# A change to a kernel

A Trainium2 kernel in raw Bass. Each change is traced through the code before it is run; then its result is given, and at the end why.

## The inputs

From the reference program:

~~~python
kernel_name = 'mk_prb_d1_jaxref_r8_18a394'
~~~

The reference program's inputs, by name, type and shape:

~~~text
L0_attn_x: float32 [8, 512, 128]
L0_attn_c_attn_w: float32 [384, 128]
L0_attn_c_attn_b: float32 [384]
L0_attn_q2l_w: float32 [32, 8]
L0_attn_q2l_b: float32 [32]
L0_attn_kv2l_w: float32 [32, 8]
L0_attn_kv2l_b: float32 [32]
L0_attn_l2o_w: float32 [8, 32]
L0_attn_l2o_b: float32 [8]
L0_attn_wqk_w: float32 [32, 32]
L0_attn_wqk_b: float32 [32]
L0_attn_cproj_w: float32 [128, 128]
L0_attn_cproj_b: float32 [128]
L0_ffn_router_w: float32 [7, 128]
L0_ffn_routing_bias: float32 [7]
L0_ffn_sw1: float32 [352, 128]
L0_ffn_sw2: float32 [128, 352]
L0_ffn_sw3: float32 [352, 128]
L0_ffn_ew1: float32 [7, 352, 128]
L0_ffn_ew2: float32 [7, 128, 352]
L0_ffn_ew3: float32 [7, 352, 128]
~~~

## The kernel

This version passes the check below. Parts that the changes do not touch are left out, as marked.

~~~python
import numpy as np
import concourse.bass as bass
from concourse import mybir
from contextlib import ExitStack
F32 = mybir.dt.float32
F32R = mybir.dt.float32r
BF16 = mybir.dt.bfloat16
I32 = mybir.dt.int32
U32 = mybir.dt.uint32
ALU = mybir.AluOpType
ACT = mybir.ActivationFunctionType
AX = mybir.AxisListType
B, T, C = 8, 512, 128
H = 16
HD = C // H
L = 32
I = 352
E = 7
P = 128
N = B * T
NT = N // P
HG = P // L
G_PER_PAIR = H // HG
PAIRS = B // 2
PT = 2 * T
QT = T // P
STEPS = PAIRS * H
GROUPS = STEPS // HG
SLOTS = 5
SBANKS = 3
KROWS = 3 * L
SROWS = KROWS + 2
VW = HD + 1
# ... lines 34 to 36 left out
IC = [P, P, I - 2 * P]
TC = 512
TT = TC // P
CHUNKS = N // TC
CW = C + 2
YRING = 4
ETILES = NT + E - 1
ETABLE = ETILES + 2
MASKED = -3.0e38
SCALE = float(L) ** -0.5
FIRST, LAST = -3, STEPS + 4
# ... lines 48 to 50 left out
TENSOR_ORDER = ('SSTSTTTSSTSTSTST', 'SSSTTTSTSTTSSSTT')
# ... lines 52 to 60 left out
XW = ETABLE // XL
KH, KL, QH, QL = range(4)
XRING = 4
ORDER = list(range(XRING, CHUNKS)) + list(range(XRING))
def columns(**widths):
    at, out = 0, {}
# ... lines 67 to 74 left out
LATE, LATE_W = columns(cosr=T, sinr=T, mask=T, wqk=P, wqk_b=1, lat_b=4)
def packed(table, width, **parts):
    out = np.zeros((P, width), np.float32)
    for name, where in table.items():
        part = np.asarray(parts[name], np.float32)
        out[:, where] = part.reshape(P, -1)
    return out
def key_tile(b, slot):
    return slot if b == 0 else QT - 1 - slot
def prob_at(b, j):
    return (j if b == 0 else QT - 1 - j), (0 if 2 * PW[j] < PCOLS else PCOLS - PW[j])
def shape_constants():
# ... lines 87 to 91 left out
    mask = np.zeros((P, T), np.float32)
# ... lines 93 to 96 left out
    return {
# ... lines 98 to 101 left out
        "cosr": np.tile(cos, (HG, 1)).astype(np.float32),
        "sinr": np.tile(sin * sign, (HG, 1)).astype(np.float32),
# ... lines 104 to 109 left out
def build(nc, d, out):
    ctx = ExitStack()
    with ctx:
        def keep(name, shape, dt):
            return ctx.enter_context(nc.sbuf_tensor(name, shape, dt))
        def sem(name):
            return ctx.enter_context(nc.semaphore(name))
        def under(*parts):
            with ExitStack() as below:
                return [below.enter_context(nc.sbuf_tensor(*part)) for part in parts]
        bank = [ctx.enter_context(nc.psum_tensor(f"bank{i}", [P, 512], F32)) for i in range(8)]
        latent = nc.dram_tensor("latent", [2, 2, C, N], F32, kind="Internal").ap()
        sorted_x = nc.dram_tensor("sorted_x", [ETABLE * P, CW], F32, kind="Internal").ap()
        early = keep("early", [P, EARLY_W], F32)
        tile_expert = keep("tile_expert", [P, ETABLE], I32)
        const_row = keep("const_row", [P, C], F32)
        w13H, = under(("w13H", [C, E, 2 * I], F32R))
        dkq = keep("dkq", [P, 4, 2, PT], F32R)
        attn_stack = ExitStack()
        with attn_stack:
            def sb(name, shape, dt):
                return attn_stack.enter_context(nc.sbuf_tensor(name, shape, dt))
            late = sb("late", [P, LATE_W], F32)
            wout = sb("wout", [C, C], F32)
            wl2 = sb("wl2", [KROWS, 4, P], F32R)
            v_all = sb("v_all", [P, NT, VB, VW], F32)
            w13, w2 = under(("w13", [C, E, 2 * I], F32), ("w2", [P, E, 3, C], F32))
# ... lines 137 to 156 stand in the diff
        rstd = sb("rstd", [P, NT], F32)
        shift = sb("shift", [P, NT], F32)
        fold = sb("fold", [P, FOLD_W], F32)
        shared = sb("shared", [P, SHARED_W], F32)
        wl2_raw = sb("wl2_raw", [KROWS, 4, P], F32)
# ... lines 162 to 174 left out
        hT = sb("hT", [P, 2, 3, TC], F32)
# ... lines 176 to 187 left out
        before, cnt, nt_e, end_e, off_e = (sb(name, [P, E], F32) for name in ("before", "cnt", "nt_e", "end_e",
                                                                             "off_e"))
        tot = pr
        tk1, tk2, tq1, tq2 = (dkq[:, kind, 1, :].bitcast(F32) for kind in range(4))
# ... lines 192 to 203 left out
        cosr, sinr, wqk = late[:, LATE["cosr"]], late[:, LATE["sinr"]], late[:, LATE["wqk"]]
        wqk_b, lat_b = late[:, LATE["wqk_b"]], late[:, LATE["lat_b"]]
# ... lines 206 to 220 left out
        xc_high, xc_low = sem("xc_high"), sem("xc_low")
        qk_ready, qk_high, qk_low = sem("qk_ready"), sem("qk_high"), sem("qk_low")
        latent_out, stk_set = sem("latent_out"), [sem(f"stk_set{G}") for G in range(3)]
        fb_ready, fb_used = sem("fb_ready"), sem("fb_used")
        k0_added, k0_high, k0_low = sem("k0_added"), sem("k0_high"), sem("k0_low")
        q0_added, q0_ready, q0_high, q0_full, q0_low = (sem("q0_added"), sem("q0_ready"), sem("q0_high"),
                                                        sem("q0_full"), sem("q0_low"))
# ... lines 228 to 232 left out
        row_sorted = sem("row_sorted")
        VG = 3
        HALVES = (range(NT // 2, NT), range(NT // 2))
# ... lines 236 to 241 stand in the diff
        X3 = d["x"].rearrange("(t p) c -> p t c", p=P)
        with nc.Block() as block:
            @block.sync
            def _(sp):
                for s, i in enumerate(ORDER):
                    if s >= XRING:
                        sp.wait_ge(xn_ready, TT * (s - XRING + 1))
                        sp.wait_ge(stats_ready, s - XRING + 1)
                    sp.dma_start(x[:, i % XRING, :, :], X3[:, TT * i:TT * (i + 1), :]).then_inc(x_in[i], 16)
                    if s == XRING - 1:
                        sp.dma_start(shared[:], d["shared"]).then_inc(shared_in, 16)
                sp.dma_start(wl2_raw[:], d["wl2"]).then_inc(wl2_in, 16)
                sp.dma_start(late[:], d["late"]).then_inc(late_in, 16)
                def store_base(c):
                    sp.wait_ge(so_added, c + 1)
                    sp.dma_start(out[TC * c:TC * (c + 1), :].rearrange("(t p) c -> p t c", p=P),
                                 x[:, c % XRING, :, :]).then_inc(base_out[c % XRING], 16)
                def reload(c):
                    sp.wait_ge(base_out[c % XRING], 16)
                    sp.dma_start(x[:, c % XRING, :, :], X3[:, TT * c:TT * (c + 1), :]).then_inc(x_again[c % XRING], 16)
                for c in range(CHUNKS):
                    cols = slice(TC * c, TC * (c + 1))
                    sp.wait_ge(qk_high, 2 * c + 2)
                    sp.wait_ge(qk_low, 2 * c + 2)
                    if c == 2:
                        sp.wait_ge(latent_out, 64)
# ... lines 268 to 270 left out
                    if c in (2, 5):
                        G = (2, 5).index(c)
                        for r, hl in enumerate((0, 0, 1)):
                            sp.dma_start(stk[L * r:L * (r + 1), G, :, :].bitcast(F32),
                                         latent[hl, :, L * G:L * (G + 1), 0:PT].rearrange("k i n -> i k n")
                                         ).then_inc(stk_set[G], 16)
                    if c == CHUNKS - 1:
                        sp.wait_ge(fb_ready, len(PIECES))
                        for r, hl in enumerate((0, 0, 1)):
                            sp.dma_start(stk[L * r:L * (r + 1), 0, :, :].bitcast(F32),
                                         latent[hl, :, 2 * L:3 * L, 0:PT].rearrange("k i n -> i k n")
                                         ).then_inc(stk_set[2], 16)
                    if c:
# ... lines 284 to 289 stand in the diff
                for G in range(3):
                    sp.wait_ge(stk_set[G], 48)
            @block.gpsimd
            def _(pool):
# ... lines 294 to 298 left out
                for i in range(ETABLE // 4):
                    pool.dma_start(sorted_x[4 * P * i:4 * P * (i + 1), :].rearrange("(p a) c -> p a c", p=P),
# ... lines 301 to 308 left out
                def add_halves(t1, t2, f, used, added):
                    half = slice(T * f, T * (f + 1))
                    pool.wait_ge(fb_used, used)
                    nc.gpsimd.tensor_tensor(t1[:, half], t1[:, half], t2[:, half], ALU.add).then_inc(added, 1)
# ... lines 313 to 338 left out
            def _(act):
# ... lines 340 to 424 left out
            def _(pe):
# ... lines 426 to 432 left out
                def values(s):
                    for j in groups_of(s):
# ... lines 435 to 437 left out
                        for k, t in enumerate(VGROUPS[j]):
                            w = VB * HD
                            last = nc.tensor.matmul(VBK[j % 2][:, w * k:w * (k + 1)], xnT[:, P * t:P * (t + 1)], wvr,
                                                    start=True, stop=True, skip_group_check=True)
                        last.then_inc(v_ready, 1)
                def fold_heads():
                    pe.wait_ge(fold_in, 16)
                    for g in range(G_PER_PAIR):
                        last = nc.tensor.matmul(FB[:, 0:C], oproj[:, g, :], kvT[:, g, :], start=(g == 0),
                                                stop=(g == G_PER_PAIR - 1), skip_group_check=True)
                    last.then_inc(m1_ready, 1)
                def fold_bias():
                    pe.wait_ge(m1_copied, 1)
                    for g in range(G_PER_PAIR):
                        last = nc.tensor.matmul(FB[:, C:C + 1], oproj[:, g, :], kvb, start=(g == 0),
# ... lines 453 to 478 left out
                def latents(c):
                    for k in range(2):
                        if c:
                            pe.wait_ge(qk_low, 2 * (c - 1) + k + 1)
                        split_product(QB[k][:], wq1H[:, k, :], wq1L[:, k, :], xcH[:, c % 2, :], xcL[:, c % 2, :]
                                      ).then_inc(qk_ready, 1)
                def shared_hidden(c, k):
                    u = 3 * c + k
                    if u >= 2:
                        pe.wait_ge(sh_gate, u - 1)
                    for half in range(2):
                        cols = slice(half * I + P * k, half * I + P * k + IC[k])
                        last = split_product(HB[2 * (u % 2) + half][0:IC[k], :], w13sH[:, cols], w13sL[:, cols],
                                             xcH[:, c % 2, :], xcL[:, c % 2, :])
                    last.then_inc(sh_ready, 1)
                def project(c, place):
                    if (c, place) not in PROJECT:
                        return
                    n = PROJECT[c, place]
                    k, f, ab = PIECES[n]
                    if n == 0:
                        pe.wait_ge(stk_set[0], 48)
                        pe.wait_ge(wl_low, 1)
                        pe.wait_ge(pos_ready, 1)
                    else:
# ... lines 504 to 509 stand in the diff
                    if f:
                        pe.wait_ge(q0_full, f)
# ... lines 512 to 522 stand in the diff
                def prefix():
                    pe.wait_ge(onehot_ready, 1)
                    pe.wait_ge(const_copied, 1)
# ... lines 526 to 530 left out
                pe.wait_ge(xt_copied, CHUNKS)
                pe.wait_ge(v_copied, len(VGROUPS))
                for c in range(CHUNKS):
                    pe.wait_ge(xc_low, c + 1)
                    latents(c)
                    project(c, 0)
                    if c == 0:
                        pe.wait_ge(ws_low, 1)
                    shared_hidden(c, 0)
# ... lines 540 to 554 stand in the diff
                def norm_stats(s):
                    i = ORDER[s]
                    dve.wait_ge(x_in[i], 16)
                    for t in range(TT * i, TT * (i + 1)):
                        last = nc.vector.bn_stats(stats[:, t, :], x[:, i % XRING, t % TT, :])
                    last.then_inc(stats_ready, 1)
                    dve.wait_ge(stats_ready, s + 1)
                    for t in range(TT * i, TT * (i + 1)):
                        last = nc.vector.bn_aggr(mv[:, t, :], stats[:, t, :])
                    last.then_inc(mean_ready, 1)
                    dve.wait_ge(mean_ready, s + 1)
                    nc.vector.tensor_scalar(sd[:, TT * i:TT * (i + 1)], mv[:, TT * i:TT * (i + 1), 1], 1e-5, None,
                                            ALU.add).then_inc(var_ready, 1)
                def inverse(s):
# ... lines 569 to 572 left out
                    nc.vector.scalar_tensor_tensor(shift[:, cols], mv[:, cols, 0], -1.0, rstd[:, cols], ALU.mult,
                                                   ALU.mult).then_inc(rstd_ready, 1)
# ... lines 575 to 702 left out
                def latent_low(c):
                    for k in range(2):
                        dve.wait_ge(qk_high, 2 * c + k + 1)
                        nc.vector.scalar_tensor_tensor(qkL[:, k, :], QB[k][:], b1[:, k:k + 1],
                                                       qkH[:, k, :].bitcast(F32), ALU.add, ALU.subtract
                                                       ).then_inc(qk_low, 1)
                def shared_gate(c, k):
                    u = 3 * c + k
                    dve.wait_ge(sh_silu, u + 1)
                    if c >= 2:
                        dve.wait_ge(so_ready, c - 1)
                    nc.vector.tensor_tensor(hT[0:IC[k], c % 2, k, :], h1[0:IC[k], u % 2, :],
                                            HB[2 * (u % 2) + 1][0:IC[k], :], ALU.mult).then_inc(sh_gate, 1)
                def rope(c, place):
                    if (c, place) not in PROJECT:
                        return
                    n = PROJECT[c, place]
                    k, f, ab = PIECES[n]
                    half = slice(T * f, T * (f + 1))
                    if n == 0:
                        dve.wait_ge(late_in, 16)
                    dve.wait_ge(fb_ready, n + 1)
                    nc.vector.scalar_tensor_tensor(((tq1, tq2), (tk1, tk2))[k][ab][:, half], FB[:],
                                                   lat_b[:, 2 * k + ab:2 * k + ab + 1], (cosr, sinr)[ab],
                                                   ALU.add, ALU.mult).then_inc(fb_used, 1)
                def shared_add(c):
                    dve.wait_ge(so_ready, c + 1)
                    if c >= XRING:
# ... lines 731 to 739 stand in the diff
                    if c + 1 < CHUNKS:
                        low(c + 1)
                    latent_low(c)
# ... lines 743 to 748 stand in the diff
                    route(c, 2)
                    shared_gate(c, 2)
                    rope(c, 2)
# ... lines 752 to 764 stand in the diff
    yn = sb("yn", [P, 2, 2 * QT, C], F32)
    yT = sb("yT", [C, QT * P], F32)
    xres = sb("xres", [P, 2 * QT, C], F32)
    scratch = sb("scratch", [P, 2, T], BF16)
    mx = sb("mx", [P, 2, 2 * QT], F32)
    mxT = sb("mxT", [2 * QT, 2, 2, P], F32R)
    rz = sb("rz", [P, 2 * QT, 2], F32)
# ... lines 772 to 782 left out
    cosr, sinr, mask = late[:, LATE["cosr"]], late[:, LATE["sinr"]], late[:, LATE["mask"]]
    wqk, wqk_b, lat_b = late[:, LATE["wqk"]], late[:, LATE["wqk_b"]], late[:, LATE["lat_b"]]
    S = bank[0:SBANKS]
# ... lines 786 to 799 stand in the diff
    st_ready, exp_done, cut_done, pv_done = sem("st_ready"), sem("exp_done"), sem("cut_done"), sem("pv_done")
    y_copied, z_ready, rz_ready, z_used = sem("y_copied"), sem("z_ready"), sem("rz_ready"), sem("z_used")
# ... lines 802 to 812 left out
    XT, YE, GT = bank[4], bank[5], bank[6:8]
# ... lines 814 to 825 left out
    def turn_part(n):
        pair, part = (n - 20) // H, (n - 20) % H
# ... lines 828 to 836 left out
    with nc.Block() as block:
        @block.sync
        def _(sp):
            def fill(m):
                g, h, slot = m // HG, m % HG, m % SLOTS
                if h == 0 and g:
                    sp.wait_ge(kl_ready, 2 * g)
                    sp.wait_ge(qh_ready, 2 * g)
                    sp.wait_ge(ql_ready, 2 * g)
                if m >= SLOTS:
                    sp.wait_ge(st_ready, 8 * (m - SLOTS) + 8)
                rows = slice(L * h, L * (h + 1))
                for r, parts in enumerate((slice(KH, QH + 1, 2), slice(KH, QL + 1, 3), slice(KL, QH + 1))):
                    sp.dma_start(KQ[L * r:L * (r + 1), :, slot, :].bitcast(F32),
# ... lines 851 to 857 stand in the diff
                    sp.wait_ge(mxT_copied, m + 1)
                    for hl in range(2):
                        sp.dma_start(KQ[KROWS + hl:KROWS + hl + 1, 1, m % SLOTS, :].bitcast(F32),
                                     mxT[:, m % 2, hl, :].bitcast(F32)).then_inc(mx_in[m % 2], 16)
                m = n + 4
                if 0 <= m < STEPS:
                    fill(m)
            for half in range(2):
                sp.wait_ge(o_added, 2 * (PAIRS - 1) + half + 1)
                rows = slice(PT * (PAIRS - 1) + T * half, PT * (PAIRS - 1) + T * (half + 1))
                sp.dma_start(out[rows, :].rearrange("(p t) c -> p t c", t=QT),
                             xres[:, QT * half:QT * (half + 1), :]).then_inc(mixed_out, 16)
        @block.gpsimd
        def _(pool):
            def add_k(G, f):
                half = slice(T * f, T * (f + 1))
                pool.wait_ge(pa_used, 8 * (G - 1) + 2 * f + 2)
                nc.gpsimd.tensor_tensor(tk1[:, half], tk1[:, half], tk2[:, half], ALU.add).then_inc(k_added, 1)
            def add_q(G, f):
                half = slice(T * f, T * (f + 1))
                pool.wait_ge(pa_used, 8 * (G - 1) + 4 + 2 * f + 2)
                nc.gpsimd.tensor_tensor(tq1[:, half], tq1[:, half], tq2[:, half], ALU.add).then_inc(q_added, 1)
# ... lines 880 to 884 left out
            def low_q(G, f):
                half = slice(T * f, T * (f + 1))
                pool.wait_ge(qf_ready, 2 * (G - 1) + f + 1)
                nc.gpsimd.tensor_tensor(dkq[:, QL, G % 2, half], tq2[:, half], dkq[:, QH, G % 2, half].bitcast(F32),
                                        ALU.subtract).then_inc(ql_ready, 1)
            WORK = {(0, 0): (add_q, 1, 1),
# ... lines 891 to 894 left out
                    (2, 0): (add_k, 0, 1),
                    (3, -1): (add_q, 0, 0),
# ... lines 897 to 909 stand in the diff
                for slot in range(QT):
                    if 0 <= n < STEPS:
                        pool.wait_ge(exp_done, 8 * n + 2 * slot + 2)
                        step = min(PW[slot], PCOLS - PW[slot])
                        diag = prob[:, n % 4, slot, 0:2 * step].rearrange("p (b k) -> p b k", b=2)[:, :, 0:P]
                        nc.gpsimd.affine_select(out=diag, in_=diag, compare_op=ALU.is_ge, fill=0.0, base=0,
                                                pattern=[[0, 2], [1, P]], channel_multiplier=-1
                                                ).then_inc(cut_done, 1)
                    turn(n, slot)
            pool.wait_ge(mixed_out, 16 * (PAIRS + 1))
            for t in range(ETILES):
# ... lines 921 to 924 left out
                pool.indirect_dma_start(out, bass.IndirectOffsetOnAxis(token[:, t:t + 1], 0), ye[:, t % YRING, :],
                                        None, compute_op=ALU.add).then_inc(scattered[t % 2], 16)
# ... lines 927 to 929 left out
        def _(act):
            def high_k(G, f):
                half = slice(T * f, T * (f + 1))
                act.wait_ge(k_added, 2 * (G - 1) + f + 1)
                if G >= 2 and f == 0:
                    for m in range(HG * (G - 2), HG * (G - 1)):
                        act.wait_ge(filled[m % SLOTS], 48 * (m // SLOTS + 1))
                nc.scalar.copy(dkq[:, KH, G % 2, half], tk1[:, half]).then_inc(kh_ready, 1)
# ... lines 938 to 950 left out
            def high_q(G, f):
                half = slice(T * f, T * (f + 1))
                act.wait_ge(wq_ready, 2 * (G - 1) + f + 1)
                nc.scalar.activation(dkq[:, QH, G % 2, half], M[:], ACT.Identity, bias=wqk_b).then_inc(qh_ready, 1)
            def full_q(G, f):
                half = slice(T * f, T * (f + 1))
                nc.scalar.activation(tq2[:, half], M[:], ACT.Identity, bias=wqk_b).then_inc(qf_ready, 1)
# ... lines 958 to 973 left out
            def load_w13(es):
                if es.start == 0:
                    act.wait_ge(pa_ready, 8 * GROUPS - 8)
                    act.wait_ge(kl_ready, 2 * GROUPS - 2)
                    act.wait_ge(wq_ready, 2 * GROUPS - 2)
# ... lines 979 to 994 stand in the diff
                    load_latents(G + 1, part)
                if n in ROWS_AT:
                    load_rows(ROWS_AT[n])
                if n in W13_AT:
                    load_w13(slice(*W13_AT[n]))
                if n == W2_AT:
                    act.dma_start(w2[:], d["w2"]).then_inc(w2_in, 16)
                if n in (STEPS, STEPS + 2):
                    copy_xT((n - STEPS) // 2)
                if n % H == 8 and 0 <= n - H < STEPS:
                    pair = n // H - 1
                    act.wait_ge(o_added, 2 * pair + 2)
                    act.dma_start(out[PT * pair:PT * (pair + 1), :].rearrange("(f p t) c -> p f (t c)", f=2, t=QT),
# ... lines 1008 to 1013 left out
                for i in range(9):
# ... lines 1015 to 1040 left out
                    if i < 8 and 0 <= n < STEPS:
# ... lines 1042 to 1045 left out
                        cell, at = prob_at(b, j)
# ... lines 1047 to 1062 left out
        def _(pe):
# ... lines 1064 to 1069 left out
            def value_round(pair, j, first, final):
                batches, head = 2 * pair // H, 2 * pair % H
                if first:
                    if pair:
                        pe.wait_ge(y_copied, pair)
                    else:
                        pe.wait_ge(y_clear, 1)
                    pe.wait_ge(cut_done, 8 * pair + 8)
                c0 = T - PW[j]
                for b in range(2):
                    cell, at = prob_at(b, j)
                    for hp in range(2):
                        q = 2 * b + hp
                        last = nc.tensor.matmul(Y[L * q:L * q + VW, c0:T],
                                                v_all[:, 2 * QT * batches + QT * b + j, head + hp, :],
                                                prob[:, (2 * pair + hp) % 4, cell, at:at + PW[j]],
                                                start=first, stop=final, skip_group_check=True)
                if final:
                    last.then_inc(pv_done, 1)
            def project(G, part, ab):
                f = part % 2
                kd = 2 - 2 * (part // 2) + ab
# ... lines 1092 to 1102 stand in the diff
                nc.tensor.matmul(out_, wH, aL, start=False, stop=False)
                return nc.tensor.matmul(out_, wL, aH, start=False, stop=True)
            def x_transpose(t):
                if t % XW == 0:
                    pe.wait_ge(xs_in[t // XW], 16)
                if t == 0:
                    pe.wait_ge(exp_done, 8 * STEPS)
# ... lines 1110 to 1112 left out
            def expert_of(t):
                return pe.value_load(tile_expert[0:1, t:t + 1], min_val=0, max_val=E - 1)
            e_of = {}
            def hidden(t):
# ... lines 1117 to 1123 left out
                for half in range(2):
                    cols = slice(I * half, I * (half + 1))
                    last = split_product(bank[2 * (t % 2) + half][:, 0:I], xsH[:, t % 2, :], xsL[:, t % 2, :],
# ... lines 1127 to 1130 left out
            def gate_transpose(u):
# ... lines 1132 to 1134 left out
                for k in range(3):
                    last = nc.tensor.transpose(GT[u % 2][0:IC[k], P * k:P * (k + 1)],
                                               gg[:, u % 2, P * k:P * k + IC[k]], ident)
                last.then_inc(gT_ready, 1)
            def last_product(u):
# ... lines 1140 to 1144 left out
                for k in range(3):
                    last = nc.tensor.matmul(YE[:, P * (u % 2):P * (u % 2 + 1)], gT[0:IC[k], u % 2, k, :],
# ... lines 1147 to 1149 left out
            def scores(m, i):
                b = i % 2
                q = QT - 1 - key_tile(b, i // 2)
                w = max(P * (q + 1), 2 * P)
                k = 8 * m + i
                if i == 0:
                    pe.wait_ge(filled[m % SLOTS], 48 * (m // SLOTS + 1))
                if k >= SBANKS:
                    pe.wait_ge(s_max, k - SBANKS + 1)
                nc.tensor.matmul(S[k % SBANKS][:, 0:w], KQ[0:KROWS, 1, m % SLOTS, T * b + P * q:T * b + P * (q + 1)],
                                 KQ[0:KROWS, 0, m % SLOTS, T * b:T * b + w], start=True, stop=True).then_inc(s_ready, 1)
            def scores_by_key(n, i):
# ... lines 1162 to 1171 left out
                nc.tensor.matmul(ST[b][:, 0:T - q0], KQ[0:SROWS, 0, n % SLOTS, T * b + P * j:T * b + P * (j + 1)],
                                 KQ[0:SROWS, 1, n % SLOTS, T * b + q0:T * (b + 1)], start=True, stop=True
                                 ).then_inc(st_ready, 1)
            def latent_scores(G, f):
                pe.wait_ge(q_added, 2 * (G - 1) + f + 1)
# ... lines 1177 to 1185 stand in the diff
                if n == STEPS:
                    x_transpose(0)
                if n == STEPS + 2:
                    x_transpose(1)
                    hidden(0)
                kinds = TENSOR_ORDER[n % 2]
                for at in range(len(kinds) + 1):
                    m = n + 1
                    if at == MAX_T_AT[n % 2] and 0 <= m < STEPS:
                        pe.wait_ge(s_max, 8 * m + 8)
                        m_free()
                        nc.tensor.transpose(MXT, mx[:, m % 2, :], ident).then_inc(mxT_ready, 1)
                        issued["mx"] += 1
# ... lines 1199 to 1202 left out
                    if at == YT_AT[n % 2] and pair is not None:
                        m_free()
                        for t in range(QT):
                            last = nc.tensor.transpose(M[:, P * t:P * (t + 1)], yn[:, pair % 2, QT * f + t, :], ident)
                        last.then_inc(ynT_ready, 1)
# ... lines 1208 to 1212 left out
                    if (n % 2, at) == SUMS_AT and pair is not None:
                        pe.wait_ge(y_copied, pair + 1)
                        m_free()
                        Z = M[:].rearrange("p (b q c) -> p q b c", b=2, q=QT)
                        for q in range(QT):
                            last = nc.tensor.transpose(Z[:, q], ysb[:, P * q:P * (q + 1)], ident)
                        last.then_inc(z_ready, 1)
                        issued["z"] += 1
                    pair, f = out_part(n)
                    if at == OUT_AT[n % 2] and pair is not None:
                        m_free()
                        for t in range(QT):
                            last = nc.tensor.matmul(M[:, C * t:C * (t + 1)], yT[:, P * t:P * (t + 1)], wout[:],
                                                    start=True, stop=True, skip_group_check=True)
                        last.then_inc(out_ready, 1)
                        issued["o"] += 1
                    pair = values_of(n)
                    if (n % 2, at) in VALUES_AT and pair is not None:
                        for j, first, final in VALUES_AT[n % 2, at]:
# ... lines 1232 to 1238 stand in the diff
            x_transpose(2)
            pe.wait_ge(z_used, STEPS // 2)
            for half in range(2):
                for t in range(QT):
                    last = nc.tensor.transpose(bank[2 + half][:, P * t:P * (t + 1)],
                                               yn[:, (PAIRS - 1) % 2, QT * half + t, :], ident)
                last.then_inc(ynT_ready, 1)
            gate_transpose(0)
            for half in range(2):
                pe.wait_ge(ynT_copied, 2 * (PAIRS - 1) + half + 1)
                for t in range(QT):
                    last = nc.tensor.matmul((Y, M)[half][:, C * t:C * (t + 1)], (yT, ysb)[half][:, P * t:P * (t + 1)],
                                            wout[:], start=True, stop=True, skip_group_check=True)
                last.then_inc(out_ready, 1)
# ... lines 1253 to 1255 left out
            for t in range(2, ETILES + 2):
# ... lines 1257 to 1259 left out
                    x_transpose(t + 2)
                if t <= ETILES:
                    gate_transpose(t - 1)
# ... lines 1263 to 1270 stand in the diff
                t1, t2 = ((tk1, tk2), (tq1, tq2))[part // 2]
                kd = 2 - 2 * (part // 2) + ab
                if G > 1 and part // 2 == 0 and ab == 0:
                    dve.wait_ge(kl_ready, 2 * (G - 2) + f + 1)
                if G > 1 and part // 2 == 1 and ab == 0:
# ... lines 1276 to 1283 stand in the diff
                    dve.wait_ge(h_ready, t - 1)
                nc.vector.tensor_tensor(xsL[:, t % 2, :], XT[:, P * (t % 2):P * (t % 2 + 1)],
                                        xsH[:, t % 2, :].bitcast(F32), ALU.subtract).then_inc(xs_low, 1)
            def split_expert(e):
                if e == 0:
                    for m in range(STEPS - HG, STEPS):
                        dve.wait_ge(filled[m % SLOTS], 48 * (m // SLOTS + 1))
                dve.wait_ge(w13_in[W13_PART[e]], 16)
                nc.vector.tensor_copy(w13H[:, e, :], w13[:, e, :]).then_inc(w_high, 1)
                dve.wait_ge(w_high, e + 1)
# ... lines 1294 to 1302 stand in the diff
                    if (n, i) in SPLIT:
                        split_expert(SPLIT[n, i])
                    if n in (STEPS + 1, STEPS + 2) and i == 0:
                        low_xT(n - STEPS - 1)
                    m = n + 1
                    if i == MAX_LOW_AT[n % 2] and 0 <= m < STEPS:
# ... lines 1309 to 1312 left out
                    if i == OUT_ADD_AT[n % 2] and pair is not None:
# ... lines 1314 to 1316 left out
                        nc.vector.tensor_tensor(rows, rows, M[:], ALU.add).then_inc(o_added, 1)
                    for ab in range(2):
                        if i == ROPE_AT[n % 2][ab] and live(G):
                            rope(G, part, ab)
                    pair = row_sums(n)
                    if i == SUMS_USED_AT and pair is not None:
                        Z = M[:].rearrange("p (t h c) -> p t h c", t=2 * QT, h=2)
# ... lines 1324 to 1327 left out
                        if head == 0 and batches >= 2:
                            dve.wait_ge(ynT_ready, 2 * (batches - 1))
# ... lines 1330 to 1350 stand in the diff
                    dve.wait_ge(silu_done, t + 1)
                    if t >= 2:
                        dve.wait_ge(gT_ready, t - 1)
                    nc.vector.tensor_tensor(gg[:, t % 2, :], g1[:, t % 2, :], bank[2 * (t % 2) + 1][:, 0:I], ALU.mult
                                            ).then_inc(gate_done, 1)
                if t % XW == 0:
                    last = min(t + XW, ETILES)
                    rows = (xs_early[:, t:last] if t < XV * XW else xs_late[:, t - XV * XW:last - XV * XW])
                    dve.wait_ge(xs_in[t // XW], 16)
                    nc.vector.tensor_copy(token[:, t:last], rows[:, :, C + 1]).then_inc(tokens_ready, 1)
                if t + 2 < ETILES:
                    low_xT(t + 2)
                if t == 0:
                    for half in range(2):
                        dve.wait_ge(out_ready, 2 * (PAIRS - 1) + half + 1)
                        rows = xres[:, QT * half:QT * (half + 1), :].rearrange("p t c -> p (t c)")
                        nc.vector.tensor_tensor(rows, rows, (Y, M)[half][:], ALU.add).then_inc(o_added, 1)
# ... lines 1368 to 1389 left out
def kernel(L0_attn_x, L0_attn_c_attn_w, L0_attn_c_attn_b, L0_attn_q2l_w, L0_attn_q2l_b, L0_attn_kv2l_w,
# ... lines 1391 to 1400 left out
    kinds = np.stack([block_diagonal(w.T, HG) for w in (q2l, q2l[swap], kv2l, kv2l[swap])], axis=1)
# ... lines 1402 to 1413 left out
    arrays = {
# ... lines 1415 to 1424 left out
        "late": packed(LATE, LATE_W, cosr=k["cosr"], sinr=k["sinr"], mask=k["mask"],
                       wqk=block_diagonal(wqk.T, HG), wqk_b=np.tile(a(L0_attn_wqk_b), HG),
                       lat_b=np.stack([np.tile(z, HG) for z in (q2lb, q2lb[swap], kv2lb, kv2lb[swap])], axis=1)),
        "wl2": np.tile(kinds, (3, 1, 1)),
# ... lines 1429 to 1440 left out
~~~

## The check

Each version is built for the chip and then run in the instruction-level simulator with its race detector on. The run must end, and the outputs must be finite and agree with the reference within bounds. A version can fail by a data race, a semaphore race, a deadlock, NaN or inf, wrong values, a read of memory that it has not written, or a refusal by the build. The simulator fills memory that was never written with NaN and refuses most reads of bytes that still belong to an earlier tile. The race detector takes semaphore waits and drains, with what follows from them, as order. Queue order serves between TensorE's matmuls and transposes, except in the row-tile case below; on another engine it does not order a compute instruction's write after an earlier compute instruction's read, whatever the distance. It also counts as data races, when nothing orders them, two engines on one PSUM bank and 32-partition quadrant, reads included; two matmuls from different row tiles of one tiling mode into one bank and quadrant; and two Pool instructions in which different Q7 cores both read or both write the same 16 partitions, the cores being counted from each operand's start partition. A wait on an engine's compute instruction covers its earlier compute instructions. Most reads of SBUF or PSUM bytes last written under another tensor's name are refused, padding included.

## Change 1, to the kernel above

~~~diff
--- before.py
+++ after.py
@@ -137,20 +137,25 @@
             w13L, = under(("w13L", [C, E, 2 * I], F32R))
             stk = sb("stk", [KROWS, 2, 2, PT], F32R)
             turns = [sb(name, [P, PT], F32) for name in ("tk1", "tk2", "tq1", "tq2")]
+            KQ_first, = under(("KQ_first", [P, 2, SLOTS, PT], F32R))
+            filled = [sem(f"filled{i}") for i in range(SLOTS)]
+            pa_ready, pa_used = sem("pa_ready"), sem("pa_used")
+            shared_state = (KQ_first, turns, filled, pa_ready, pa_used)
             base_out = [sem(f"base_out{i}") for i in range(XRING)]
             prologue(nc, d, bank, sem, early, tile_expert, const_row, wout, wl2, v_all, late, stk, dkq, latent, sorted_x, out,
-                     base_out)
+                     base_out, shared_state)
             attention(nc, d, bank, sem, sb, early, late, wout, wl2, v_all, stk, turns, dkq, (w13, w13H, w13L, w2),
-                      latent, tile_expert, const_row, sorted_x, out, under, base_out)
+                      latent, tile_expert, const_row, sorted_x, out, under, base_out, shared_state)
 def prologue(nc, d, bank, sem, early, tile_expert, const_row, wout, wl2, v_all, late, stk, dkq, latent, sorted_x, out,
-             base_out):
+             base_out, shared_state):
+    KQ_first, turns, filled, pa_ready, pa_used = shared_state
     tmp = ExitStack()
     with tmp:
         def sb(name, shape, dt):
             return tmp.enter_context(nc.sbuf_tensor(name, shape, dt))
         x = sb("x", [P, XRING, TT, C], F32)
+        xnT = sb("xnT", [C, N], F32)
         xn = sb("xn", [P, NT, CW], F32)
-        xnT = sb("xnT", [C, N], F32)
         stats = sb("stats", [P, NT, 6], F32)
         mv = sb("mv", [P, NT, 2], F32)
         sd = sb("sd", [P, NT], F32)
@@ -236,6 +241,8 @@
         VGROUPS = [list(ts[k:k + VG]) for ts in HALVES for k in range(0, len(ts), VG)]
         def groups_of(s):
             return [j for j, ts in enumerate(VGROUPS) if ts[-1] // TT == ORDER[s]]
+        def shared_bank(c):
+            return SY if c < CHUNKS - 1 else HB[0]
         PIECES = [(k, f, ab) for k in (1, 0) for f in range(2) for ab in range(2)]
         PROJECT = {(3, 2): 0, (4, 1): 1, (4, 2): 2, (5, 1): 3, (5, 2): 4, (6, 0): 5, (6, 1): 6, (6, 2): 7}
         XT, VBK, HB, QB, SY, FB = bank[0:2], bank[2:4], bank[0:4], bank[4:6], bank[6], bank[7]
@@ -284,6 +291,16 @@
                         store_base(c - 1)
                     if 2 <= c < 2 + XRING:
                         reload(c - 2 + XRING)
+                sp.wait_ge(xc_high, CHUNKS)
+                sp.wait_ge(xc_low, CHUNKS)
+                for i in range(2):
+                    sp.wait_ge(base_out[i], 32)
+                sp.wait_ge(k0_low, 2)
+                sp.wait_ge(q0_high, 2)
+                sp.wait_ge(q0_low, 2)
+                for r, parts in enumerate((slice(KH, QH + 1, 2), slice(KH, QL + 1, 3), slice(KL, QH + 1))):
+                    sp.dma_start(KQ_first[L * r:L * (r + 1), :, 0, :].bitcast(F32),
+                                 dkq[0:L, parts, 0, :].bitcast(F32)).then_inc(filled[0], 16)
                 store_base(CHUNKS - 1)
                 sp.wait_ge(latent_out, 32 * CHUNKS)
                 sp.wait_ge(late_in, 16)
@@ -504,6 +521,16 @@
                         pe.wait_ge(fb_used, n)
                     nc.tensor.matmul(FB[:], wl2[:, 2 * k + ab, :], stk[:, 0, k, T * f:T * (f + 1)], start=True, stop=True
                                      ).then_inc(fb_ready, 1)
+                def project_next(n):
+                    part, ab = n // 2, n % 2
+                    k, f = 1 - part // 2, part % 2
+                    if n == 0:
+                        pe.wait_ge(stk_set[1], 48)
+                        pe.wait_ge(qk_low, 2 * CHUNKS)
+                    if n >= 2:
+                        pe.wait_ge(pa_used, n - 1)
+                    nc.tensor.matmul(QB[n % 2][:], wl2[:, 2 * k + ab, :], stk[:, 1, k, T * f:T * (f + 1)], start=True,
+                                     stop=True).then_inc(pa_ready, 1)
                 def query_product(f):
                     pe.wait_ge(q0_added, f + 1)
                     pe.wait_ge(fb_used, len(PIECES))
@@ -512,11 +539,11 @@
                     nc.tensor.matmul(FB[:], wqk, tq1[:, T * f:T * (f + 1)], start=True, stop=True).then_inc(q0_ready, 1)
                 def shared_out(c):
                     pe.wait_ge(sh_gate, 3 * c + 3)
-                    if c:
+                    if 0 < c < CHUNKS - 1:
                         pe.wait_ge(so_added, c)
                     for t in range(TT):
                         for k in range(3):
-                            last = nc.tensor.matmul(SY[:, C * t:C * (t + 1)], hT[0:IC[k], c % 2, k, P * t:P * (t + 1)],
+                            last = nc.tensor.matmul(shared_bank(c)[:, C * t:C * (t + 1)], hT[0:IC[k], c % 2, k, P * t:P * (t + 1)],
                                                     w2s[0:IC[k], k, :], start=(k == 0), stop=(k == 2),
                                                     skip_group_check=True)
                     last.then_inc(so_ready, 1)
@@ -540,15 +567,25 @@
                     if c == 1:
                         prefix()
                     project(c, 1)
+                    if c == CHUNKS - 1:
+                        break
                     shared_hidden(c, 1)
                     shared_hidden(c, 2)
                     project(c, 2)
-                    if c == 7:
-                        query_product(1)
                     if c:
                         shared_out(c - 1)
-                    if c == 6:
+                    if c == CHUNKS - 2:
                         query_product(0)
+                project_next(0)
+                shared_hidden(CHUNKS - 1, 1)
+                project_next(1)
+                query_product(1)
+                shared_out(CHUNKS - 2)
+                project_next(2)
+                project_next(3)
+                shared_hidden(CHUNKS - 1, 2)
+                for n in range(4, 8):
+                    project_next(n)
                 shared_out(CHUNKS - 1)
             @block.vector
             def _(dve):
@@ -731,9 +768,16 @@
                         dve.wait_ge(x_again[c % XRING], 16)
                     for t in range(TT * c, TT * (c + 1)):
                         row = x[:, c % XRING, t % TT, :]
-                        last = nc.vector.scalar_tensor_tensor(row, SY[:, C * (t % TT):C * (t % TT + 1)],
+                        last = nc.vector.scalar_tensor_tensor(row, shared_bank(c)[:, C * (t % TT):C * (t % TT + 1)],
                                                               w_shared[:, t:t + 1], row, ALU.mult, ALU.add)
                     last.then_inc(so_added, 1)
+                def rope_next(n):
+                    part, ab = n // 2, n % 2
+                    half = slice(T * (part % 2), T * (part % 2 + 1))
+                    kd = 2 - 2 * (part // 2) + ab
+                    dve.wait_ge(pa_ready, n + 1)
+                    nc.vector.scalar_tensor_tensor(turns[n // 4 * 2 + ab][:, half], QB[n % 2][:], lat_b[:, kd:kd + 1],
+                                                   (cosr, sinr)[ab], ALU.add, ALU.mult).then_inc(pa_used, 1)
                 low(0)
                 clip_logits()
                 for c in range(CHUNKS):
@@ -743,6 +787,8 @@
                     rope(c, 0)
                     route(c, 0)
                     shared_gate(c, 0)
+                    if c == CHUNKS - 1:
+                        break
                     rope(c, 1)
                     route(c, 1)
                     shared_gate(c, 1)
@@ -752,13 +798,22 @@
                     route(c, 3)
                     if c:
                         shared_add(c - 1)
+                rope_next(0)
+                shared_gate(CHUNKS - 1, 1)
+                rope_next(1)
+                shared_add(CHUNKS - 2)
+                rope_next(2)
+                rope_next(3)
+                shared_gate(CHUNKS - 1, 2)
+                for n in range(4, 8):
+                    rope_next(n)
                 shared_add(CHUNKS - 1)
 def attention(nc, d, bank, sem, sb, early, late, wout, wl2, v_all, stk, turns, dkq, expert_weights, latent, tile_expert,
-              const_row, sorted_x, out, under, base_out):
+              const_row, sorted_x, out, under, base_out, shared_state):
     _, g1 = under(("before_g1", [P, (SLOTS - 1) * PT], F32), ("g1", [P, 2, I], F32))
     _, gg = under(("before_gg", [P, (2 * SLOTS - 1) * PT], F32), ("gg", [P, 2, I], F32))
     KQ = sb("KQ", [P, 2, SLOTS, PT], F32R)
-    tk1, tk2, tq1, tq2 = turns
+    _, (tk1, tk2, tq1, tq2), filled, pa_ready, pa_used = shared_state
     w13, w13H, w13L, w2 = expert_weights
     prob = sb("prob", [P, 4, QT, PCOLS], F32)
     ysb = sb("ysb", [P, T], F32)
@@ -786,14 +841,10 @@
     ST = bank[SBANKS:SBANKS + 2]
     Y, PA, M = bank[5], bank[6], bank[7]
     MXT = M[0:2 * QT, 0:P]
-    def projected(G, part, ab):
-        return PA if G > 1 else (PA, ST[0], ST[1])[(2 * part + ab) % 3]
     y_clear, minus_set, ones_set = sem("y_clear"), sem("minus_set"), sem("ones_set")
     stk_in = [sem(f"stk_in{i}") for i in range(2)]
-    pa_ready, pa_used = sem("pa_ready"), sem("pa_used")
     k_added, q_added, kh_ready, kl_ready = sem("k_added"), sem("q_added"), sem("kh_ready"), sem("kl_ready")
     wq_ready, qh_ready, qf_ready, ql_ready = sem("wq_ready"), sem("qh_ready"), sem("qf_ready"), sem("ql_ready")
-    filled = [sem(f"filled{i}") for i in range(SLOTS)]
     mx_in = [sem(f"mx_in{i}") for i in range(2)]
     s_ready, s_max = sem("s_ready"), sem("s_max")
     mxT_ready, mxT_high, mxT_copied = sem("mxT_ready"), sem("mxT_high"), sem("mxT_copied")
@@ -851,7 +902,6 @@
                                  dkq[rows, parts, g % 2, :].bitcast(F32)).then_inc(filled[slot], 16)
             for i in range(XRING):
                 sp.wait_ge(base_out[i], 32)
-            fill(0)
             for n in range(FIRST, LAST):
                 m = n + 1
                 if 0 <= m < STEPS:
@@ -897,13 +947,14 @@
                     (3, 0): (low_k, 0, 0)}
             def turn(n, slot):
                 G, part = chunk(n)
-                if (part, slot) in WORK:
+                if (part, slot) in WORK and (n, slot) != (FIRST, 0):
                     op, back, f = WORK[part, slot]
                     if live(G - back):
                         op(G - back, f)
+            add_q(1, 0)
+            add_q(1, 1)
             add_k(1, 0)
             add_k(1, 1)
-            add_q(1, 0)
             low_k(1, 0)
             for n in range(FIRST, LAST):
                 turn(n, -1)
@@ -979,16 +1030,16 @@
                     act.wait_ge(ql_ready, 2 * GROUPS - 2)
                 act.dma_start(w13[:, es, :], d["w13"][:, es, :]).then_inc(w13_in[W13_PART[es.start]], 16)
             ROWS_AT, W2_AT = {4: 3, 20: 4, 51: 0, 53: 1, 55: 2}, 62
+            high_q(1, 0)
+            full_q(1, 0)
+            for f in range(2):
+                high_k(1, f)
             act.wait_ge(minus_set, 1)
             for i in range(XRING):
                 act.wait_ge(base_out[i], 32)
             act.dma_start(KQ[KROWS:SROWS, 0, :, :].bitcast(F32).rearrange("h s (a n) -> h (s a) n", n=T),
                           ysb[0:SROWS - KROWS, :].unsqueeze(1).to_broadcast([SROWS - KROWS, SLOTS * PT // T, T])
                           ).then_inc(ones_set, 16)
-            for f in range(2):
-                high_k(1, f)
-            high_q(1, 0)
-            full_q(1, 0)
             for n in range(FIRST, LAST):
                 G, part = chunk(n)
                 if part < 3 and live(G + 1):
@@ -1092,11 +1143,8 @@
                 use = 8 * (G - 1) + 2 * part + ab
                 if part == 0 and ab == 0 and G >= 3:
                     pe.wait_ge(stk_in[G % 2], 48 * ((G - 1) // 2))
-                if G >= 2:
-                    pe.wait_ge(pa_used, use)
-                elif use >= 3:
-                    pe.wait_ge(pa_used, use - 2)
-                nc.tensor.matmul(projected(G, part, ab)[:], wl2[:, kd, :], stk[:, G % 2, 1 - part // 2, T * f:T * (f + 1)], start=True,
+                pe.wait_ge(pa_used, use)
+                nc.tensor.matmul(PA[:], wl2[:, kd, :], stk[:, G % 2, 1 - part // 2, T * f:T * (f + 1)], start=True,
                                  stop=True).then_inc(pa_ready, 1)
             def split_product(out_, wH, wL, aH, aL):
                 nc.tensor.matmul(out_, wH, aH, start=True, stop=False)
@@ -1177,9 +1225,8 @@
                 m_free()
                 nc.tensor.matmul(M[:], wqk, tq1[:, T * f:T * (f + 1)], start=True, stop=True).then_inc(wq_ready, 1)
                 issued["wq"] += 1
-            for part in range(4):
-                for ab in range(2):
-                    project(1, part, ab)
+            for i in range(8):
+                scores(0, i)
             latent_scores(1, 0)
             for n in range(FIRST, LAST):
                 G, part = chunk(n)
@@ -1232,7 +1279,7 @@
                             value_round(pair, j, first, final)
                     if at < len(kinds):
                         i = kinds[:at].count(kinds[at])
-                        if kinds[at] == "S" and 0 <= n + 2 < STEPS:
+                        if kinds[at] == "S" and 1 <= n + 2 < STEPS:
                             scores(n + 2, i)
                         if kinds[at] == "T" and 0 <= n < STEPS:
                             scores_by_key(n, i)
@@ -1263,8 +1310,6 @@
                 last_product(t - 2)
         @block.vector
         def _(dve):
-            nc.vector.memset(ysb[0:SROWS - KROWS, :], -1.0).then_inc(minus_set, 1)
-            nc.vector.memset(Y[:], 0.0).then_inc(y_clear, 1)
             def rope(G, part, ab):
                 f = part % 2
                 half = slice(T * f, T * (f + 1))
@@ -1276,8 +1321,21 @@
                     dve.wait_ge(wq_ready, 2 * (G - 2) + f + 1)
                     dve.wait_ge(ql_ready, 2 * (G - 2) + f + 1)
                 dve.wait_ge(pa_ready, 8 * (G - 1) + 2 * part + ab + 1)
-                nc.vector.scalar_tensor_tensor((t1, t2)[ab][:, half], projected(G, part, ab)[:], lat_b[:, kd:kd + 1], (cosr, sinr)[ab],
+                nc.vector.scalar_tensor_tensor((t1, t2)[ab][:, half], PA[:], lat_b[:, kd:kd + 1], (cosr, sinr)[ab],
                                                ALU.add, ALU.mult).then_inc(pa_used, 1)
+            def row_max(m, i):
+                b = i % 2
+                q = QT - 1 - key_tile(b, i // 2)
+                w = P * (q + 1)
+                k = 8 * m + i
+                dve.wait_ge(s_ready, k + 1)
+                if k >= 2:
+                    dve.wait_ge(s_max, k - 1)
+                if i == 0 and m >= 2:
+                    dve.wait_ge(mxT_ready, m - 1)
+                nc.vector.tensor_tensor_reduce(scratch[:, i % 2, 0:w], S[k % SBANKS][:, 0:w], mask[:, T - w:T],
+                                               1.0, MASKED, ALU.add, ALU.max,
+                                               mx[:, m % 2, QT * b + q:QT * b + q + 1]).then_inc(s_max, 1)
             def low_xT(t):
                 dve.wait_ge(xs_high, t + 1)
                 if t >= 2:
@@ -1294,9 +1352,10 @@
                 nc.vector.tensor_tensor(w13L[:, e, :], w13[:, e, :], w13H[:, e, :].bitcast(F32), ALU.subtract
                                         ).then_inc(w_low, 1)
             SPLIT = {(62, 2): 0, (62, 4): 1, (62, 6): 2, (63, 1): 3, (63, 3): 4, (63, 5): 5, (64, 1): 6}
-            for part in range(4):
-                for ab in range(2):
-                    rope(1, part, ab)
+            for i in range(8):
+                row_max(0, i)
+            nc.vector.memset(ysb[0:SROWS - KROWS, :], -1.0).then_inc(minus_set, 1)
+            nc.vector.memset(Y[:], 0.0).then_inc(y_clear, 1)
             for n in range(FIRST, LAST):
                 G, part = chunk(n)
                 for i in range(9):
@@ -1330,21 +1389,8 @@
                         o = yn[:, batches % 2, :, HD * head:HD * (head + 2)].rearrange("p t (h d) -> p t h d", h=2)
                         nc.vector.tensor_tensor(o, Z[:, :, :, 0:HD], rz[:].unsqueeze(3).to_broadcast([P, 2 * QT, 2, HD]),
                                                 ALU.mult).then_inc(z_used, 1)
-                    if i < 8 and 0 <= n + 2 < STEPS:
-                        m = n + 2
-                        b = i % 2
-                        q = QT - 1 - key_tile(b, i // 2)
-                        w = P * (q + 1)
-                        k = 8 * m + i
-                        dve.wait_ge(s_ready, k + 1)
-                        if k >= 2:
-                            dve.wait_ge(s_max, k - 1)
-                        if i == 0 and m >= 2:
-                            dve.wait_ge(mxT_ready, m - 1)
-                        nc.vector.tensor_tensor_reduce(scratch[:, i % 2, 0:w], S[k % SBANKS][:, 0:w], mask[:, T - w:T],
-                                                       1.0, MASKED, ALU.add, ALU.max,
-                                                       mx[:, m % 2, QT * b + q:QT * b + q + 1]
-                                                       ).then_inc(s_max, 1)
+                    if i < 8 and 1 <= n + 2 < STEPS:
+                        row_max(n + 2, i)
             dve.wait_ge(xres_in, 32 * PAIRS)
             for t in range(ETILES + 2):
                 if t < ETILES:
~~~

### Trace

1. The hunks in order.
- Hunk 1 (line 137) adds `KQ_first, = under(("KQ_first", [P, 2, SLOTS, PT], F32R))`. It lifts `filled`, `pa_ready` and `pa_used` out of `attention` into `shared_state`, and places `xnT` before `xn` in the prologue.
- Hunk 2 adds `shared_bank(c)`: SY, or HB[0] for c = 7.
- Hunk 3 adds SP waits and three DMAs into `KQ_first[..., 0, :]`, incrementing `filled[0]`.
- Hunks 4 to 6 add `project_next` on QB, move `query_product` and split the last chunk's tail on PE.
- Hunks 7 to 9 add `rope_next` and the matching tail on Vector.
- The next hunks take `turns`, `filled`, `pa_ready` and `pa_used` from `shared_state`, and drop `projected`, `fill(0)` and the G = 1 projection loops.
- On Pool and Activation, `add_q` and `high_q` are reordered.
- On PE and Vector, `scores(0, i)` and `row_max(0, i)` are hoisted before the loop.

2. Where is `KQ_first`? `under` enters the tensors in a stack of its own and leaves it, so the space is free again afterwards. `KQ_first` therefore begins right after the last of `turns`. The prologue's `tmp` starts at that address too: x takes 4*4*128*4 = 8192 bytes (0 to 8191), xnT takes 4096*4 = 16384 (8192 to 24575), then xn. In `attention`, both `under` calls return their space and `KQ = sb("KQ", [P, 2, SLOTS, PT], F32R)` is the first lasting allocation. KQ has the same address and shape as `KQ_first`.

3. Which bytes do the new DMAs write? A slot is 1024*4 = 4096 bytes. Index [0, slot 0] is bytes 0 to 4095; index [1, slot 0] starts at 5*4096 = 20480 and ends at 24575. The first lies in x ring entries 0 and 1 (2048 bytes each), the second in the tail of xnT. The swap of xnT and xn produces this placement.

4. Are x entries 0 and 1 free by then? `base_out[0]` gets 16 from chunk 0 and 16 from chunk 4; `base_out[1]` from chunks 1 and 5. The loop at c = 7 has already called `store_base(6)`, so both 32s can arrive. `store_base(4)` waited `so_added` 5, after Vector's last access to that entry. `sp.wait_ge(base_out[i], 32)` closes it.

5. Is the tail of xnT free? The waits on `xc_high` and `xc_low` at 8 cover the splits. PE's value products precede `latents(7)` on PE, and SP waited `qk_low` 16 after it. The route and prefix readers are partly left out; what is printed shows no later use of xnT.

6. Is the source ready? `k0_low`, `q0_high` and `q0_low` at 2 cover both halves of dkq slot 0, with KH before KL. `query_product(1)` on PE depends on none of these SP waits, and the final `store_base(7)` comes after them, so no cycle appears. `filled[0]` reaches 48 from three DMAs.

7. Does the projection move line up? For n = 0: k = 1, f = 0, `wl2[:, 2]`, bank 4. The old part 0 used kd = 2 and `stk[:, 1, 1, 0:512]`: equal. For n = 3: part 1, k = 1, f = 1, kd = 3, target tk2's second half. For n = 7: k = 0, f = 1, kd = 1, tq2. At n = 2 `pa_used` 1 frees QB[0]; n = 0 waits `qk_low` 16, so the latent readers are finished. After eight, both semaphores stand at 8, which `pe.wait_ge(pa_used, use)` with use = 8 for G = 2 expects.

8. Does the PE and Vector tail deadlock? PE: project_next 0, hidden(7,1), project_next 1, query 1, out(6), project_next 2 and 3, hidden(7,2), then 4 to 7. Vector: rope 0, gate(7,1), rope 1, add(6), rope 2 and 3, gate(7,2), then 4 to 7. Hidden (7,1) has u = 22 and needs `sh_gate` 21, given by gate(7,0). Out(6) needs `so_added` 6, given by add(5) at c = 6. The orders match pairwise.

9. HB[0] for the last output: u = 22 used HB[0] and HB[1], u = 23 used HB[2] and HB[3]. `pe.wait_ge(sh_gate, 24)` follows the gate of u = 22, which waited `sh_silu` 23, so the reader of HB[0] is done. The Vector break at c = 7 also skips `route(7, 1)` to `route(7, 3)`; route's body is left out, and nothing is concluded from it.

10. Attention's first reads. PE begins with `for i in range(8): scores(0, i)`. With m = 0, i = 0, the line `pe.wait_ge(filled[m % SLOTS], 48 * (m // SLOTS + 1))` asks for filled[0] ≥ 48: already met. Then the matmul reads `KQ[0:KROWS, 1, 0, ...]` and `KQ[0:KROWS, 0, 0, ...]`. Question: who wrote these bytes, under the name KQ? `fill(0)` is deleted. The SP loop calls `fill(m)` with m = n + 4 from n = -3, so the first is fill(1), into slot 1; rows 0 to 95 of slot 0 are next written by fill(5), which waits `st_ready` 8, after all of step 0. The Activation DMA writes only rows KROWS to SROWS, not rows 0 to 95.

11. So rows 0 to 95 of slot 0 were last written by the prologue DMAs through `KQ_first`. `attention` unpacks it as `_` and never reads it; all reads use the separate tensor KQ. The addresses agree and the values would be right, but the check refuses most reads of bytes last written under another tensor's name. Other places avoid this: `w13H`, `g1` and `gg` are written and read through the same handle, and `turns` are passed as objects. No printed line writes KQ slot 0 under its own name before `scores(0, 0)`.

12. The remaining reorderings. Pool does add_q(1,0), add_q(1,1), add_k twice; `turn` skips (FIRST, 0), so add_q(1,1) runs once. `row_max(0, i)` needs only `s_ready`, and the memsets afterwards release `minus_set`; Activation's earlier `high_q` needs `wq_ready` from `latent_scores(1, 0)`, which follows scores(0, 7) on PE. No cycle is seen.

13. Weighing. Ordering, banks and counts hold in the printed lines. The one certain fault, on every schedule, is the first score matmul of attention reading slot 0 through KQ while its bytes belong to `KQ_first`. The forecast is a refused read there.

Verdict before the run: it reads memory that it has not written, or goes out of bounds (chance of passing: 14 in 100).

### Result

The version read memory that it had not written, or went out of bounds.

~~~text
RuntimeError: Attempt to read data for sbuf tensor KQ (id: 70) accessed memory that's potentially conflicting with
  - KQ_first (line 119, 
~~~

## Trying a fix

Steps 10 and 11 found it. The refused tensor KQ (id 70) is read by `scores(0, 0)`; KQ_first, its line number 119, is the handle of the prologue's slot 0 DMAs. The message is cut after that number. A repair can use one handle over reserved space.

~~~diff
--- before.py
+++ after.py
@@ -813,6 +813,6 @@
     _, g1 = under(("before_g1", [P, (SLOTS - 1) * PT], F32), ("g1", [P, 2, I], F32))
     _, gg = under(("before_gg", [P, (2 * SLOTS - 1) * PT], F32), ("gg", [P, 2, I], F32))
-    KQ = sb("KQ", [P, 2, SLOTS, PT], F32R)
-    _, (tk1, tk2, tq1, tq2), filled, pa_ready, pa_used = shared_state
+    sb("KQ_space", [P, 2, SLOTS, PT], F32R)
+    KQ, (tk1, tk2, tq1, tq2), filled, pa_ready, pa_used = shared_state
     w13, w13H, w13L, w2 = expert_weights
     prob = sb("prob", [P, 4, QT, PCOLS], F32)
~~~

The fills, the row of ones, the maxima and both score products now use the handle that wrote slot 0, while `KQ_space` holds the same bytes, so later tensors keep their addresses and the space total is unchanged. Counts do not move. The remaining risk is a race or a missing `route` part after the break at c = 7, hidden because the run stopped early and those bodies are left out. Chance of passing: 80 in 100.

The patched version passed the check.

The run confirms that one handle for writer and readers passes the check; the patched version was not run on a chip. Addresses, instructions and waits stay the same, so the patch only quiets the check over name bookkeeping, and gives up no overlap and no part of the change. The forecast's "the row of ones" is false: the DMA fills two rows, KROWS to SROWS, with -1.0. Its `route` risk was a guess at left-out lines.

## Why change 1 failed

The deciding rule is the check's: most reads of SBUF or PSUM bytes last written under another tensor's name are refused, and this matmul's read is one of them. Before the change `fill(0)` wrote slot 0 through KQ itself. Both tensors lie at the same place with equal shape, and `filled[0]` orders write before read, so on this point only the checker objects. Chip behaviour was not run.

The trace in hindsight. Steps 10 and 11 decided it, and they hold. Step 8 has a false statement. It says of `sh_gate` 21 "given by gate(7,0)"; gate(7,0) is u = 21 and gives 22, while 21 comes from gate(6,2), u = 20. The wait is met earlier, so its conclusion of no cycle stands. Step 12 says that `row_max(0, i)` "needs only `s_ready`"; from k = 2 it also waits for `s_max` at k - 1, which the earlier `row_max` calls on Vector give, so this closes no cycle either. Step 1 puts the taking of `turns`, `filled`, `pa_ready` and `pa_used` from `shared_state` after hunk 9; the unpacking line stands in hunk 9 itself. The byte ranges in step 3 recount correctly. Steps 5, 6 and 12 lean on lines left out (the other `xnT` readers, the low-part writers, `chunk`). The patched version leaves those waits alone and passed, so the simulator met no fault there.

To carry over. When a first fill moves into an earlier phase through a released tensor at the same address, check that later readers use that same handle, or that the bytes are written again under the readers' own name first: matching address, shape and semaphores do not satisfy a check that tracks writes by tensor name.
